# A change to a kernel

A Trainium2 kernel in raw Bass. Each change is traced through the code before it is run; then its result is given, and at the end why.

## The inputs

From the reference program:

~~~python
kernel_name = 'mk_vit_tower_cls_d1_tok_img1024_r4_1972a4'
~~~

The reference program's inputs, by name, type and shape:

~~~text
x: float32 [32, 64, 256, 4]
cls_tok: float32 [1, 1, 256]
L0_tok_Wq_w: float32 [64, 64]
L0_tok_Wq_b: float32 [64]
L0_tok_Wk_w: float32 [64, 64]
L0_tok_Wk_b: float32 [64]
L0_tok_Wv_w: float32 [64, 64]
L0_tok_Wv_b: float32 [64]
L0_tok_w_bias: float32 [256, 256]
L0_tok_out_w: float32 [256, 256]
L0_tok_out_b: float32 [256]
L0_tok_ln_g: float32 [256]
L0_tok_ln_b: float32 [256]
L0_tok_local_mask: bool [256, 256]
L0_attn_Wq: float32 [256, 256]
L0_attn_Wkv: float32 [256, 1280]
L0_attn_Wout: float32 [1024, 256]
L0_ffn_g1: float32 [256]
L0_ffn_Wq: float32 [256, 256]
L0_ffn_Wdkv: float32 [256, 128]
L0_ffn_Wuk: float32 [128, 256]
L0_ffn_Wuv: float32 [128, 256]
L0_ffn_Wo: float32 [256, 256]
L0_ffn_g2: float32 [256]
L0_ffn_gate_w: float32 [256, 8]
L0_ffn_w1: float32 [8, 256, 512]
L0_ffn_w2: float32 [8, 512, 256]
~~~

## The kernel

This version passes the check below. Parts that the changes do not touch are left out, as marked.

~~~python
from contextlib import ExitStack
import numpy as np
import concourse.bass as bass
from concourse import mybir
class Names:
    pass
F32 = mybir.dt.float32
F32R = mybir.dt.float32r
BF16 = mybir.dt.bfloat16
U8 = mybir.dt.uint8
I32 = mybir.dt.int32
U32 = mybir.dt.uint32
# ... lines 13 to 15 left out
P = 128
F, L, H = 64, 256, 4
MODEL = F * H
KT = MODEL // P
LT = L // P
SEQ = L + 1
HEADS, DK, DV = 16, 16, 64
PAIRS = HEADS // 2
GROUPS = HEADS // 4
QCOLS = L + 2
# ... lines 26 to 32 stand in the diff
MASKED = -1e30
CROWS = 80
ROOT_GUESS = 0x5F3759DF
ROOT_STEPS = 12
TINY = 1e-36
def sbuf(nc, ctx, name, shape, dt=F32):
    return ctx.enter_context(nc.sbuf_tensor(name, shape, dt))
# ... lines 40 to 42 left out
def sems(nc, ctx, *names):
    held = [nc.alloc_semaphore(n) for n in names]
    ctx.callback(release, nc, held)
    return held
def power(pool, out, x, exponent):
    e = exponent[0:out.shape[0], :]
    while len(e.shape) < len(out.shape):
        e = e.unsqueeze(len(e.shape))
    return pool.tensor_tensor(out, x, e.to_broadcast(list(out.shape)), ALU.pow)
def load_constants(nc, v, a):
    with ExitStack() as ctx:
# ... lines 54 to 76 left out
        sums = sbuf(nc, ctx, "c_sums", [P, 5, HEADS])
# ... lines 78 to 82 left out
        ps = ctx.enter_context(nc.psum_tensor("ps0", [P, 8, 512], F32))
        (zeroed, tables, ld_bd, ld_w, ld_mask, ld_bias, ld_cls, all_rows, mask_f, wb_ready, wbT, bias_split,
         cls_stats, cls_norm, cls_T, cls_Tc, cls_proj, cls_sq, cls_ss, cls_rn, cls_unit, cls_vb, cls_mul, cls_sum,
         cls_pair, cls_step, cls_v, identr, cls_lift, cls_rstd, powers, wv_high, ew_done) = sems(
# ... lines 87 to 92 left out
        def _(sp):
# ... lines 94 to 110 left out
            for hh in range(2):
                rows = slice(hh * F, (hh + 1) * F)
# ... lines 113 to 133 left out
        def _(pool):
# ... lines 135 to 150 left out
            pool.affine_select(out=v.ident[:], in_=v.ident[:], compare_op=ALU.not_equal, fill=1.0, base=0,
                               pattern=[[-1, P]], channel_multiplier=1).then_inc(tables, 1)
# ... lines 153 to 155 left out
            pool.affine_select(out=v.causal_q[:], in_=v.causal_q[:], compare_op=ALU.is_ge, fill=MASKED, base=0,
                               pattern=[[0, 2], [-1, P]], channel_multiplier=1).then_inc(tables, 1)
            pool.affine_select(out=v.causal_k[:], in_=v.causal_k[:], compare_op=ALU.is_ge, fill=MASKED, base=1,
                               pattern=[[-1, 2], [1, P + 1]], channel_multiplier=-1).then_inc(tables, 1)
            for r in range(3):
                pool.affine_select(out=mask80[:], in_=mask80[:], compare_op=ALU.not_equal, fill=1.0, base=-32 * r,
                                   pattern=[[-1, HEADS], [0, DV]], channel_multiplier=1).then_inc(tables, 1)
# ... lines 163 to 185 left out
        def _(act):
# ... lines 187 to 201 left out
        def _(dve):
# ... lines 203 to 301 left out
        def _(pe):
# ... lines 303 to 327 left out
def mixer_and_attention(nc, v, a, nb):
    with ExitStack() as ctx:
# ... lines 330 to 343 left out
        xh = sbuf(nc, ctx, "xh", [P, KT, L], F32R)
        xl = sbuf(nc, ctx, "xl", [P, KT, L], F32R)
# ... lines 346 to 386 left out
        ps = ctx.enter_context(nc.psum_tensor("psA", [P, 8, 512], F32))
# ... lines 388 to 398 left out
        (sim_done, relu_done, prob_done, av_done, o_copied, o_sq, o_ss, ss_done, cleared) = sems(
            nc, ctx, "sim_done", "relu_done", "prob_done", "av_done", "o_copied", "o_sq", "o_ss", "ss_done", "cleared")
# ... lines 401 to 411 left out
        VPIECES = ((0, 0, 4), (0, 1, 5), (1, 0, 7), (1, 1, 4))
# ... lines 413 to 425 left out
        def _(sp):
# ... lines 427 to 476 left out
            with sp.Fori(1, nb - 3) as i:
                done, at, now = sp.snap(i - 1), sp.snap(i + 3), sp.snap(i + 1)
# ... lines 479 to 495 left out
        def _(pool):
# ... lines 497 to 555 left out
        def _(act):
# ... lines 557 to 658 left out
        def _(dve):
# ... lines 660 to 668 left out
            def tokens(j):
# ... lines 670 to 731 left out
            def value_sums(j, n):
                t, half, _ = VPIECES[n]
# ... lines 734 to 904 left out
        def _(pe):
# ... lines 906 to 1176 left out
def class_tokens(nc, v, a, nb):
    NP = PAIRS * nb
    NT = NP // P
    with ExitStack() as ctx:
# ... lines 1181 to 1188 left out
        on = sbuf(nc, ctx, "b_on", [P, PAIRS, nb])
# ... lines 1190 to 1202 left out
        base = sbuf(nc, ctx, "b_base", [nb, MODEL])
        ps = ctx.enter_context(nc.psum_tensor("psB", [P, 8, 512], F32))
# ... lines 1205 to 1215 left out
        def _(sp):
# ... lines 1217 to 1219 left out
            rows = a.bs[0:nb * SEQ].rearrange("(n s) d -> n s d", s=SEQ)[:, 0, :]
# ... lines 1221 to 1224 left out
        def _(pool):
# ... lines 1226 to 1241 left out
            pool.affine_select(out=v.lower[:], in_=v.lower[:], compare_op=ALU.is_gt, fill=0.0, base=0,
                               pattern=[[1, NEXP], [-1, NEXP]], channel_multiplier=0)
            pool.affine_select(out=v.earlier[:], in_=v.earlier[:], compare_op=ALU.is_gt, fill=0.0, base=0,
                               pattern=[[1, P]], channel_multiplier=-1)
        @block.scalar
        def _(act):
# ... lines 1248 to 1253 left out
        def _(dve):
# ... lines 1255 to 1299 left out
        def _(pe):
# ... lines 1301 to 1335 left out
def latent_attention(nc, v, a, nb):
    with ExitStack() as ctx:
# ... lines 1338 to 1350 left out
        cT = sbuf(nc, ctx, "m_cT", [P, SEQ])
# ... lines 1352 to 1355 left out
        own = sbuf(nc, ctx, "m_own", [P, GROUPS, 4])
        ownp = sbuf(nc, ctx, "m_ownp", [P, GROUPS, 4])
        add = sbuf(nc, ctx, "m_add", [P, 2, LT, 4, DK + 1])
# ... lines 1359 to 1364 left out
        on = sbuf(nc, ctx, "m_on", [P, LT, MODEL])
        oT = sbuf(nc, ctx, "m_oT", [P, KT, L])
        x = sbuf(nc, ctx, "m_x", [P, LT, MODEL])
        base = sbuf(nc, ctx, "m_base", [P, LT, MODEL])
        pad = a.bs.shape[0] - nb * SEQ
        zparts = max(n for n in range(1, P + 1) if pad % n == 0)
        zrow = sbuf(nc, ctx, "m_zrow", [P, pad // zparts * MODEL])
# ... lines 1372 to 1379 stand in the diff
        gt = sbuf(nc, ctx, "r_gt", [P, LT, NEXP, NEXP])
        eqm = sbuf(nc, ctx, "r_eqm", [P, LT, NEXP, NEXP])
        rank = sbuf(nc, ctx, "r_rank", [P, LT, NEXP])
# ... lines 1383 to 1387 left out
        ex = sbuf(nc, ctx, "r_ex", [P, LT])
        es = sbuf(nc, ctx, "r_es", [P, LT])
# ... lines 1390 to 1392 left out
        ps = ctx.enter_context(nc.psum_tensor("psC", [P, 8, 512], F32))
        w_loaded, idle_row, idle_clear = sems(nc, ctx, "m_w_loaded", "m_idle_row", "m_idle_clear")
        (pad_done, preset, h2_loaded, vl_done, stored, ln_stats, rooted, y_done, kept, hn_done, hn_T, hT_done, lat_done,
         cT_done, k_done, k_copied, v_done, v_copied, q_done, q_copied, kcls_done, pool_step) = sems(
# ... lines 1397 to 1399 left out
        (s_done, max_done, nm_done, qx_done, t_done, own_done, own_exp, exp_done, vl_ready, pv_done, o_copied, back_done,
         rec_done, on_done, on_turned, oT_done, wo_done, x_done, base_done, add_done, ow_done) = sems(
# ... lines 1402 to 1404 left out
        (x_sq, rms, r_rooted, z_done, z_copied, z_turned, zT_done, lg_done, lg_read, rank_step, ranked, chosen, eb_done,
         ex_done, counted, placed, slot_step, gate_step, slots, rows_out) = sems(
# ... lines 1407 to 1412 left out
        def need(eng, sem, n):
            if not isinstance(n, int) or n > 0:
                eng.wait_ge(sem, n)
# ... lines 1416 to 1428 left out
        def _(sp):
            def load_h2(j, d, loaded):
                need(sp, h2_loaded, loaded)
                sp.dma_start(h2[:, d].rearrange("p t n -> p (t n)"),
                             a.hs[bass.ds(j, 1)].rearrange("n p m -> p (n m)")).then_inc(h2_loaded, 16)
            def results(i, done):
                sp.wait_ge(base_done, done)
                sp.dma_start(bs_rows[bass.ds(i, 1)].rearrange("n (t p) d -> p (n t) d", p=P),
                             base[:]).then_inc(stored, 16)
            def sample(i, d, before, behind):
                at = (i, i + 2, i - 1, 2 * i + 2, 16 * i + 32)
                if not isinstance(i, int):
                    at = [sp.snap(n) for n in at]
                now, two, back, kept_at, h2_at = at
# ... lines 1443 to 1445 left out
                if before:
                    results(back, now)
            def last(i, d):
                results(i, i + 1)
            w1_rows = a.w1.rearrange("e (k p) n -> p (e k) n", p=P)
            w2_rows = a.w2.rearrange("e (m p) d -> p (e m) d", p=P)
            w1_raw = v.w1raw[:].rearrange("p e (k n) -> p (e k) n", k=KT)
            w2_raw = v.w2raw[:].rearrange("p e (m d) -> p (e m) d", m=MT)
            n_parts = NEXP * KT
            turns = (nb - 6) // 2
            def load_weights(n):
                two = 2 * n if isinstance(n, int) else sp.snap(2 * n)
                sp.dma_start(w1_raw[:, bass.ds(n, 1)], w1_rows[:, bass.ds(n, 1)]).then_inc(w_loaded, 16)
                sp.dma_start(w2_raw[:, bass.ds(two, 2)], w2_rows[:, bass.ds(two, 2)]).then_inc(w_loaded, 16)
            sp.wait_ge(pad_done, 1)
            sp.dma_start(a.bs[nb * SEQ:nb * SEQ + pad].rearrange("(p r) d -> p (r d)", p=zparts),
# ... lines 1462 to 1471 stand in the diff
                    load_weights(turns + i)
            with sp.Fori(0, turns) as n:
                sample(2 * n + 3, 1, 3, 2)
# ... lines 1475 to 1480 left out
            sp.wait_ge(idle_clear, 16 * (v.idle_rows // P))
# ... lines 1482 to 1484 left out
        def _(pool):
# ... lines 1486 to 1488 left out
            def keep(j, d):
                need(pool, base_done, j - 1)
                pool.wait_ge(y_done, LT * j + LT)
                pool.sem_inc(pool_step, 1)
# ... lines 1493 to 1497 left out
            def token_copy(i, e):
                pool.wait_ge(z_done, LT * i)
                pool.sem_inc(pool_step, 1)
                pool.tensor_copy(tn[:, e, 1, :, 0:MODEL], tn[:, e, 0, :, 0:MODEL]).then_inc(z_copied, 1)
                for s in range(2):
                    pool.tensor_copy(tn[:, e, s, :, MODEL + 1],
                                     v.token[:, bass.ds(i - 1, 1)].rearrange("p a t -> p (a t)")).then_inc(z_copied, 1)
            def scatter(i, d, pieces=range(2 * LT)):
                first = isinstance(i, int) and i == 2
                rows = slice(0, nb if first else P)
                pool.wait_ge(z_copied, 3 * i - 3)
                pool.wait_ge(slots, i - 1)
                if first:
                    pool.wait_ge(idle_clear, 16 * (v.idle_rows // P))
                for n in [n for n in pieces if not first or n < 2]:
# ... lines 1513 to 1515 left out
                    pool.sem_inc(pool_step, 1)
                    pool.indirect_dma_start(
                        v.xg, bass.IndirectOffsetOnAxis(ap=idx[rows, d, s, t:t + 1], axis=0),
                        tn[rows, d, s, t], None).then_inc(rows_out, 16)
# ... lines 1520 to 1542 left out
            pool.memset(nm[:], 0.0).then_inc(preset, 1)
            pool.memset(both[:], 0.0).then_inc(preset, 1)
            pool.memset(vlast[:, :, :, DK:DK + 1], 1.0).then_inc(preset, 1)
# ... lines 1546 to 1554 stand in the diff
            samples(pool, sample, last)
            pool.wait_ge(rows_out, sent(nb - 2) + 32)
        @block.scalar
        def _(act):
            def copy_turned(j):
                act.wait_ge(hn_T, j + 1)
                act.activation(hT[:], ps[:, BA, :].rearrange("p (k n) -> p k n", k=KT), ACT.Copy).then_inc(hT_done, 1)
            def copy_latent(j):
                act.wait_ge(lat_done, j + 1)
                act.activation(cT[:, 1:SEQ], ps[:, BA, 0:L], ACT.Copy).then_inc(cT_done, 1)
# ... lines 1565 to 1570 left out
            def copy_queries(j, d, c):
                act.wait_ge(q_done, 2 * j + c + 1)
                for b in range(2):
                    act.activation(qT[:, d, 2 * c + b, :], ps[:, (BA, BB)[c], 0:L], ACT.Copy,
                                   scale=v.half[:, b:b + 1]).then_inc(q_copied, 1)
            def copy_values(j, d):
                act.wait_ge(v_done, j + 1)
                act.activation(V[:, d, :, :, 0:DK], ps[:, BA, :].rearrange("p (t h d) -> p t h d", t=LT, d=DK),
                               ACT.Copy).then_inc(v_copied, 1)
            def copy_output(i, g):
                act.wait_ge(pv_done, 4 * i + g + 1)
                act.activation(oa[:, g % 2, :], ps[:, OB + g % 2, 0:L], ACT.Copy).then_inc(o_copied, 1)
            def copy_turned_output(i):
                act.wait_ge(on_turned, i + 1)
                act.activation(oT[:], ps[:, BB, :].rearrange("p (k n) -> p k n", k=KT), ACT.Copy).then_inc(oT_done, 1)
            def powers(i, g):
                act.wait_ge(own_done, 4 * i + g + 1)
                act.activation(ownp[:, g], own[:, g], ACT.Exp).then_inc(own_exp, 1)
# ... lines 1589 to 1592 left out
            def token_squares(i, rows):
                need(act, x_done, i)
                need(act, rms, i)
                for t in range(LT):
                    act.activation(rsq[:, t], rows[:, t], ACT.Square, accum_out=ms[:, 0, t:t + 1]).then_inc(x_sq, 1)
            def copy_turned_tokens(i):
                act.wait_ge(z_turned, i)
                need(act, lg_done, LT * i - LT)
                act.activation(zT[:], ps[:, BA, :].rearrange("p (k n) -> p k n", k=KT), ACT.Copy).then_inc(zT_done, 1)
            def gate_powers(i):
                act.wait_ge(eb_done, i - 1)
                need(act, slots, i - 2)
                act.activation(ex[:], eb[:], ACT.Exp).then_inc(ex_done, 1)
# ... lines 1606 to 1652 left out
        def _(dve):
# ... lines 1654 to 1745 left out
            def choose(i):
# ... lines 1747 to 1749 left out
                other = lg[:].unsqueeze(2).to_broadcast([P, LT, NEXP, NEXP])
# ... lines 1751 to 1856 left out
        def _(pe):
# ... lines 1858 to 1928 left out
            def scores(i, d, g):
# ... lines 1930 to 1939 left out
                for t in (1, 0):
                    cols, keys_t = (slice(0, SEQ), SEQ) if t else (slice(SEQ, SEQ + 1 + P), 1 + P)
                    for h in range(4):
                        rows = slice(32 * h, 32 * h + 32)
# ... lines 1944 to 1961 left out
            def lowered_scores(i, d, g):
                pe.wait_ge(qx_done, 4 * i + g + 1)
                for t in range(LT):
                    for h in range(4):
                        rows = slice(32 * h, 32 * h + 32)
# ... lines 1967 to 2002 left out
            def output(i, t):
                pe.wait_ge(oT_done, i + 1)
                for k in range(KT):
                    last = pe.matmul(ps[:, BB, t * MODEL:(t + 1) * MODEL], oT[:, k, t * P:(t + 1) * P], v.wo[:, k, :],
                                     start=k == 0, stop=k == KT - 1, skip_group_check=True)
                last.then_inc(wo_done, 1)
# ... lines 2009 to 2053 left out
            def last(i, d):
# ... lines 2055 to 2060 left out
                for t in range(LT):
                    output(i, t)
# ... lines 2063 to 2076 left out
def load_experts(nc, v, a):
    with ExitStack() as ctx:
        n_tab = v.tile_no.shape[1]
        spare = v.w1raw[:].rearrange("p e n -> p (e n)")
        used = 0
        def table(n, *dims, dt=F32):
            nonlocal used
            flat = spare[0:1, used:used + n]
            used += n
            flat = flat if dt is F32 else flat.bitcast(dt)
            return flat.rearrange("p (a b) -> p a b", b=dims[0]) if dims else flat
        rows, tiles, ends, skip = (table(NEXP) for _ in range(4))
# ... lines 2089 to 2102 stand in the diff
        unsent = [(v.last_fill, 2), (v.last_fill, 3)] + [(1 - v.last_fill, n) for n in range(2 * LT)]
        fill = v.fill[0:1, v.last_fill]
        def low_part(eng, n):
            h, l, raw, e = parts[n]
            eng.wait_ge(hi_done, n + 1)
            return eng.tensor_tensor(l[:, e], raw[:, e], h[:, e].bitcast(F32), ALU.subtract)
        @block.sync
        def _(sp):
            sp.wait_ge(misc, 6)
# ... lines 2112 to 2120 stand in the diff
                act.activation(h[:, e], raw[:, e], ACT.Copy).then_inc(hi_done, 1)
# ... lines 2122 to 2135 stand in the diff
                               pattern=[[-1, P]], channel_multiplier=1)
            for n, (d, piece) in enumerate(unsent):
                t, s = piece // 2, piece % 2
                if n:
                    pool.wait_ge(rows_out, 16 * n)
                pool.sem_inc(out_step, 1)
                pool.indirect_dma_start(v.xg, bass.IndirectOffsetOnAxis(ap=v.idx[:, d, s, t:t + 1], axis=0),
# ... lines 2143 to 2146 left out
        def _(dve):
            dve.tensor_copy(tail[:], fill).then_inc(tails, 1)
            for n in range(spent):
                low_part(dve, n).then_inc(spent_done, 1)
            dve.wait_ge(spent_done, spent)
            dve.wait_ge(misc, 6)
# ... lines 2153 to 2168 stand in the diff
            dve.tensor_tensor(past, b.unsqueeze(2).to_broadcast([1, n_tab, NEXP]),
                              ends.unsqueeze(1).to_broadcast([1, n_tab, NEXP]), ALU.is_ge).then_inc(step, 1)
            dve.wait_ge(step, 9)
            dve.tensor_tensor(moved, past, skip.unsqueeze(1).to_broadcast([1, n_tab, NEXP]),
                              ALU.mult).then_inc(step, 1)
            dve.tensor_reduce(expert, past, AX.X, ALU.add).then_inc(step, 1)
            dve.wait_ge(step, 10)
            dve.tensor_reduce(row, moved, AX.X, ALU.add).then_inc(step, 1)
# ... lines 2177 to 2227 stand in the diff
                load(b, b % XD)
            with sp.Fori(0, (n_tiles - 1) // XD) as i:
                for d in range(XD):
                    sp.wait_ge(x_lo, XD * i + d + 4)
                    load(sp.snap(XD * i + d + XD + 3), (d + 3) % XD)
            n_loads = n_tiles - 1 + XD + 3
            for d in range(XD):
                sp.wait_ge(x_loaded[d], 16 * ((n_loads + XD - 1 - d) // XD))
# ... lines 2236 to 2380 stand in the diff
    v.wvl = sbuf(nc, ctx, "wvl", [P, KT, 1024], F32R)
    v.wkv_bd = sbuf(nc, ctx, "wkv_bd", [P, 2 * P])
    v.wq_bd = sbuf(nc, ctx, "wq_bd", [P, P])
# ... lines 2384 to 2396 left out
def front_stages(nc, v, a, nb, held):
    with ExitStack() as ctx:
# ... lines 2399 to 2430 left out
        v.w1raw, v.w2raw, v.tn, v.idx = [
            held.enter_context(nc.sbuf_tensor(name, shape, dt, side="right"))
            for name, shape, dt in (("w1raw", [P, NEXP, KT * HID], F32), ("w2raw", [P, NEXP, KT * HID], F32),
                                    ("tn", [P, 2, 2, LT, ROW], F32), ("idx", [P, 2, 2, LT], U32))]
        class_tokens(nc, v, a, nb)
        latent_attention(nc, v, a, nb)
def build(nc, a, out):
# ... lines 2438 to 2450 stand in the diff
    v.xg = nc.dram_tensor("xg", (NEXP * v.rows_e + v.idle_rows, ROW), F32, kind="Internal").ap()
    with ExitStack() as ctx:
        v.fill = sbuf(nc, ctx, "fill", [P, 2, NEXP])
        with ExitStack() as held:
# ... lines 2455 to 2466 stand in the diff
        experts(nc, v, out)
def kernel(**inputs):
    import concourse.bacc as bacc
# ... lines 2470 to 2473 left out
    arrays = {
# ... lines 2475 to 2481 left out
        "wqk": np.concatenate([g["L0_attn_Wq"], wk], axis=1), "wv": wv, "wout": g["L0_attn_Wout"],
        "g1": g["L0_ffn_g1"].reshape(1, MODEL), "ffn_wq": g["L0_ffn_Wq"], "wdkv": g["L0_ffn_Wdkv"],
        "wukv": np.concatenate([g["L0_ffn_Wuk"], g["L0_ffn_Wuv"]], axis=1), "wo": g["L0_ffn_Wo"],
        "g2": g["L0_ffn_g2"].reshape(1, MODEL), "gate_w": g["L0_ffn_gate_w"], "w1": g["L0_ffn_w1"],
        "w2": g["L0_ffn_w2"],
    }
    nb = g["x"].shape[0]
    rows = -(-nb * SEQ // CHUNK) * CHUNK
# ... lines 2490 to 2520 left out
    a.w1 = args["w1"]
    a.w2 = args["w2"]
    a.xs = nc.dram_tensor("xs", (rows, MODEL), F32, kind="Internal").ap()
    a.bs = nc.dram_tensor("bs", (rows, MODEL), F32, kind="Internal").ap()
# ... lines 2525 to 2527 left out
    out = nc.dram_tensor("out_rows", (rows, MODEL), F32, kind="ExternalOutput").ap()
# ... lines 2529 to 2531 left out
~~~

## The check

Each version is built for the chip and then run in the instruction-level simulator with its race detector on. The run must end, and the outputs must be finite and agree with the reference within bounds. A version can fail by a data race, a semaphore race, a deadlock, NaN or inf, wrong values, a read of memory that it has not written, or a refusal by the build. The simulator fills memory that was never written with NaN and refuses most reads of bytes that still belong to an earlier tile. The race detector takes semaphore waits and drains, with what follows from them, as order. Queue order serves between TensorE's matmuls and transposes, except in the row-tile case below; on another engine it does not order a compute instruction's write after an earlier compute instruction's read, whatever the distance. It also counts as data races, when nothing orders them, two engines on one PSUM bank and 32-partition quadrant, reads included; two matmuls from different row tiles of one tiling mode into one bank and quadrant; and two Pool instructions in which different Q7 cores both read or both write the same 16 partitions, the cores being counted from each operand's start partition. A wait on an engine's compute instruction covers its earlier compute instructions. Most reads of SBUF or PSUM bytes last written under another tensor's name are refused, padding included.

## Change 1, to the kernel above

~~~diff
--- before.py
+++ after.py
@@ -26,7 +26,7 @@
 KCOLS = L + 4
 NEXP, HID = 8, 512
 MT = HID // P
-TOKT, TOKW = 5, 128
+TILE = 2 * P
 CHUNK = 66 * P
 ROW = MODEL + 2
 LN_EPS, RMS_EPS, L2_EPS = 1e-5, 1e-6, 1e-12
@@ -1372,8 +1372,8 @@
         rsq = sbuf(nc, ctx, "r_sq", [P, LT, MODEL])
         ms = sbuf(nc, ctx, "r_ms", [P, 3, LT])
         tn, idx = v.tn, v.idx
-        idle_no = sbuf(nc, ctx, "m_idle_no", [P, 1], I32)
-        idle_rows = sbuf(nc, ctx, "m_idle_rows", [P, ROW])
+        idle_no = sbuf(nc, ctx, "m_idle_no", [P, TILE // P], I32)
+        idle_rows = sbuf(nc, ctx, "m_idle_rows", [P, TILE // P, ROW])
         zT = sbuf(nc, ctx, "r_zT", [P, KT, L])
         lg = sbuf(nc, ctx, "r_lg", [P, LT, NEXP])
         mx = sbuf(nc, ctx, "r_mx", [P, LT])
@@ -1462,10 +1462,10 @@
                          zrow[0:zparts, 0:pad // zparts * MODEL]).then_inc(stored, 16)
             load_h2(0, 0, 0)
             load_h2(1, 1, 16)
-            sp.wait_ge(idle_row, 2)
+            sp.wait_ge(idle_row, 3)
             for n in range(v.idle_rows // P):
                 r = NEXP * v.rows_e + n * P
-                sp.dma_start(v.xg[r:r + P], idle_rows[:]).then_inc(idle_clear, 16)
+                sp.dma_start(v.xg[r:r + P], idle_rows[:, n % (TILE // P)]).then_inc(idle_clear, 16)
             for i in range(3):
                 sample(i, i % 2, i, 2)
                 if turns + i < n_parts:
@@ -1546,9 +1546,11 @@
             pool.memset(add[:], 0.0).then_inc(preset, 1)
             pool.memset(zrow[:], 0.0).then_inc(pad_done, 1)
             pool.memset(idle_rows[:], 0.0)
-            pool.iota(idle_no[:], pattern=[[0, 1]], base=v.out_rows - P, channel_multiplier=1).then_inc(idle_row, 1)
+            pool.iota(idle_no[:], pattern=[[P, TILE // P]], base=v.no_token, channel_multiplier=1).then_inc(idle_row, 1)
             pool.wait_ge(idle_row, 1)
-            pool.tensor_copy(idle_rows[:, MODEL + 1:MODEL + 2], idle_no[:]).then_inc(idle_row, 1)
+            pool.iota(idle_no[v.spare:P, 1:2], pattern=[[0, 1]], base=v.no_token, channel_multiplier=1).then_inc(idle_row, 1)
+            pool.wait_ge(idle_row, 2)
+            pool.tensor_copy(idle_rows[:, :, MODEL + 1], idle_no[:]).then_inc(idle_row, 1)
             roots(0)
             keep(0, 0)
             roots(1)
@@ -2089,14 +2091,13 @@
         up, tiles_i = (table(NEXP, dt=I32) for _ in range(2))
         sums = table(NEXP * NEXP, NEXP)
         past, moved = (table(n_tab * NEXP, NEXP) for _ in range(2))
-        b, expert, row, free, other, idle_tile, until = (table(n_tab) for _ in range(7))
-        after, pairs_before = (table(n_tab, dt=I32) for _ in range(2))
+        b, expert, row, other, begun, idle_tile, until = (table(n_tab) for _ in range(7))
         spent = -(-used // (KT * HID))
         tail = sbuf(nc, ctx, "p_tail", [1, NEXP], I32)
-        last_no = sbuf(nc, ctx, "last_no", [P, 1], I32)
+        last_no = sbuf(nc, ctx, "last_no", [P, TILE // P], I32)
         hi_done, spent_done, rows_out, out_step, misc = sems(nc, ctx, "w_hi", "w_spent", "p_rows_out", "p_out_step",
                                                              "d_misc")
-        step, wait_step, tails, cleared = sems(nc, ctx, "p_step", "p_wait_step", "p_tails", "p_cleared")
+        step, wait_step, numbered, tails, cleared = sems(nc, ctx, "p_step", "p_wait_step", "p_numbered", "p_tails", "p_cleared")
         block = ctx.enter_context(nc.Block())
         parts = [(v.w1h, v.w1l, v.w1raw, e) for e in range(NEXP)] + [(v.w2h, v.w2l, v.w2raw, e) for e in range(NEXP)]
         by_pool = (6, 8, 10, 12, 14)
@@ -2112,9 +2113,10 @@
             sp.wait_ge(tails, 1)
             sp.wait_ge(rows_out, 16 * len(unsent))
             for ex in range(NEXP):
-                r = sp.value_load(tail[0:1, ex:ex + 1], min_val=ex * v.rows_e, max_val=(ex + 1) * v.rows_e - P)
-                sp.dma_start(v.xg[bass.ds(r, P)], v.zeros[:]).then_inc(cleared, 16)
-            sp.wait_ge(cleared, 16 * NEXP)
+                r = sp.value_load(tail[0:1, ex:ex + 1], min_val=ex * v.rows_e, max_val=(ex + 1) * v.rows_e - TILE)
+                for h in range(TILE // P):
+                    sp.dma_start(v.xg[bass.ds(sp.snap(r + h * P), P)], v.zeros[:, h]).then_inc(cleared, 16)
+            sp.wait_ge(cleared, 16 * NEXP * (TILE // P))
         @block.scalar
         def _(act):
             for h, _, raw, e in parts:
@@ -2122,14 +2124,16 @@
         @block.gpsimd
         def _(pool):
             pool.memset(v.zeros[:], 0.0).then_inc(misc, 1)
-            pool.iota(last_no[:], pattern=[[0, 1]], base=v.out_rows - P, channel_multiplier=1).then_inc(misc, 1)
+            pool.iota(last_no[:], pattern=[[P, TILE // P]], base=v.no_token, channel_multiplier=1).then_inc(misc, 1)
             for e in range(NEXP):
                 pool.memset(v.region[:, e:e + 1], float(e * v.rows_e))
             pool.iota(v.tile_no[:], pattern=[[1, v.tile_no.shape[1]]], base=0, channel_multiplier=0)
             pool.memset(v.upto[:], 1.0).then_inc(misc, 1)
             pool.memset(v.identd[:], 0.0).then_inc(misc, 1)
             pool.wait_ge(misc, 4)
-            pool.tensor_copy(v.zeros[:, MODEL + 1:MODEL + 2], last_no[:]).then_inc(misc, 2)
+            pool.iota(last_no[v.spare:P, 1:2], pattern=[[0, 1]], base=v.no_token, channel_multiplier=1).then_inc(numbered, 1)
+            pool.wait_ge(numbered, 1)
+            pool.tensor_copy(v.zeros[:, :, MODEL + 1], last_no[:]).then_inc(misc, 2)
             pool.affine_select(out=v.upto[:], in_=v.upto[:], compare_op=ALU.is_ge, fill=0.0, base=0,
                                pattern=[[1, NEXP], [-1, NEXP]], channel_multiplier=0).then_inc(misc, 1)
             pool.affine_select(out=v.identd[:], in_=v.identd[:], compare_op=ALU.not_equal, fill=1.0, base=0,
@@ -2153,16 +2157,16 @@
             dve.tensor_tensor(rows, fill, v.region[0:1, :], ALU.subtract).then_inc(step, 1)
             dve.tensor_copy(b, v.tile_no[:]).then_inc(step, 1)
             dve.wait_ge(step, 1)
-            dve.tensor_scalar(up, rows, float(P - 1), None, ALU.add).then_inc(step, 1)
+            dve.tensor_scalar(up, rows, float(TILE - 1), None, ALU.add).then_inc(step, 1)
             dve.wait_ge(step, 3)
-            dve.tensor_scalar(tiles_i, up, 7, None, ALU.logical_shift_right).then_inc(step, 1)
+            dve.tensor_scalar(tiles_i, up, 8, None, ALU.logical_shift_right).then_inc(step, 1)
             dve.wait_ge(step, 4)
             dve.tensor_copy(tiles, tiles_i).then_inc(step, 1)
             dve.wait_ge(step, 5)
             dve.wait_ge(misc, 7)
             dve.tensor_tensor(sums, tiles.unsqueeze(1).to_broadcast([1, NEXP, NEXP]), v.upto[0:1],
                               ALU.mult).then_inc(step, 1)
-            dve.tensor_scalar(skip, tiles, -float(P), float(v.rows_e), ALU.mult, ALU.add).then_inc(step, 1)
+            dve.tensor_scalar(skip, tiles, -float(TILE), float(v.rows_e), ALU.mult, ALU.add).then_inc(step, 1)
             dve.wait_ge(step, 6)
             dve.tensor_reduce(ends, sums, AX.X, ALU.add).then_inc(step, 1)
             dve.wait_ge(step, 8)
@@ -2177,51 +2181,59 @@
             dve.wait_ge(step, 11)
             dve.tensor_scalar(v.tile_e[:], expert, float(NEXP - 1), None, ALU.min).then_inc(step, 1)
             dve.wait_ge(step, 12)
-            dve.scalar_tensor_tensor(v.tile_row[:], b, float(P), row, ALU.mult, ALU.add).then_inc(step, 1)
-            dve.tensor_scalar(after, b, 1.0, None, ALU.add).then_inc(wait_step, 1)
-            dve.tensor_tensor(other[:, 1:n_tab], expert[:, 1:n_tab], expert[:, 0:n_tab - 1],
+            dve.scalar_tensor_tensor(v.tile_row[:], b, float(TILE), row, ALU.mult, ALU.add).then_inc(step, 1)
+            dve.tensor_scalar(begun, b, 16.0, None, ALU.mult).then_inc(wait_step, 1)
+            dve.tensor_tensor(other[:, 0:n_tab - 1], expert[:, 1:n_tab], expert[:, 0:n_tab - 1],
                               ALU.not_equal).then_inc(wait_step, 1)
             dve.tensor_scalar(idle_tile, expert, float(NEXP), None, ALU.is_ge).then_inc(wait_step, 1)
-            dve.wait_ge(wait_step, 1)
-            dve.tensor_scalar(pairs_before, after, 1, None, ALU.logical_shift_right).then_inc(wait_step, 1)
             dve.wait_ge(wait_step, 3)
-            dve.tensor_tensor(other[:, 1:n_tab], other[:, 1:n_tab], idle_tile[:, 1:n_tab], ALU.max).then_inc(wait_step, 1)
+            dve.tensor_tensor(other[:, 0:n_tab - 1], other[:, 0:n_tab - 1], idle_tile[:, 0:n_tab - 1],
+                              ALU.max).then_inc(wait_step, 1)
             dve.wait_ge(wait_step, 4)
-            dve.tensor_scalar(free, pairs_before, 16.0, -16.0, ALU.mult, ALU.add).then_inc(wait_step, 1)
-            dve.wait_ge(wait_step, 6)
-            dve.scalar_tensor_tensor(until[:, 1:n_tab], other[:, 1:n_tab], 16.0, free[:, 1:n_tab], ALU.mult,
+            dve.scalar_tensor_tensor(v.half_wait[:, 0:n_tab - 1], other[:, 0:n_tab - 1], 16.0, begun[:, 0:n_tab - 1],
+                                     ALU.mult, ALU.add)
+            dve.scalar_tensor_tensor(until[:, 1:n_tab], other[:, 0:n_tab - 1], 16.0, begun[:, 0:n_tab - 1], ALU.mult,
                                      ALU.add).then_inc(wait_step, 1)
-            dve.wait_ge(wait_step, 7)
+            dve.wait_ge(wait_step, 5)
             dve.tensor_scalar(v.tile_wait[:, 1:n_tab], until[:, 1:n_tab], 16.0, None, ALU.max)
             for n in range(spent, len(parts)):
                 if n not in by_pool:
                     low_part(dve, n)
 def experts(nc, v, out):
     with ExitStack() as ctx:
-        XD = 4
-        x = sbuf(nc, ctx, "e_x", [P, XD, ROW])
-        meta = sbuf(nc, ctx, "e_meta", [P, XD, 2])
-        xh = sbuf(nc, ctx, "e_xh", [P, 2, KT, P], F32R)
-        xl = sbuf(nc, ctx, "e_xl", [P, 2, KT, P], F32R)
-        S = sbuf(nc, ctx, "e_S", [P, 2, HID])
-        sh = sbuf(nc, ctx, "e_sh", [P, 2, MT, P], F32R)
-        sl = sbuf(nc, ctx, "e_sl", [P, 2, MT, P], F32R)
-        y = sbuf(nc, ctx, "e_y", [P, XD, MODEL])
-        dest = sbuf(nc, ctx, "e_dest", [P, XD], U32)
+        XD, HT = 4, TILE // P
+        x = sbuf(nc, ctx, "e_x", [P, XD, HT, ROW])
+        meta = sbuf(nc, ctx, "e_meta", [P, XD, HT, 2])
+        xh = sbuf(nc, ctx, "e_xh", [P, 2, KT, TILE], F32R)
+        xl = sbuf(nc, ctx, "e_xl", [P, 2, KT, TILE], F32R)
+        S = sbuf(nc, ctx, "e_S", [P, 2, MT, TILE])
+        sh = sbuf(nc, ctx, "e_sh", [P, 2, MT, TILE], F32R)
+        sl = sbuf(nc, ctx, "e_sl", [P, 2, MT, TILE], F32R)
+        w1 = sbuf(nc, ctx, "e_w1", [P, 2, 2, KT * HID], F32R)
+        y = sbuf(nc, ctx, "e_y", [P, XD, HT, MODEL])
+        dest = sbuf(nc, ctx, "e_dest", [P, XD, HT], U32)
         ps = ctx.enter_context(nc.psum_tensor("psE", [P, 8, 512], F32))
         x_loaded = sems(nc, ctx, *[f"e_x{d}" for d in range(XD)])
-        x_T, x_hi, x_lo, hid_done, silu_done, s_T, s_hi, s_lo, w2_done, y_done, y_free, y_clear, added0, added1 = sems(
-            nc, ctx, "e_x_T", "e_x_hi", "e_x_lo", "e_hid", "e_silu", "e_s_T", "e_s_hi", "e_s_lo", "e_w2", "e_y",
-            "e_y_free", "e_y_clear", "e_added0", "e_added1")
+        x_T, x_hi, x_lo, hid_done, silu_done, s_hi, s_lo, w2_done, y_done, y_free, y_step, added0, added1, w1_high, w1_low = sems(
+            nc, ctx, "e_x_T", "e_x_hi", "e_x_lo", "e_hid", "e_silu", "e_s_hi", "e_s_lo", "e_w2", "e_y",
+            "e_y_free", "e_y_step", "e_added0", "e_added1", "e_w1_high", "e_w1_low")
         block = ctx.enter_context(nc.Block())
         n_tiles = v.n_tiles
-        top = v.xg.shape[0] - P
-        HB, SB, XB, YB = 0, 2, 4, 6
+        top = v.xg.shape[0] - TILE
+        def registers(eng, name):
+            return [eng.alloc_register(f"expert_{name}{n}") for n in range(XD)]
+        def read_experts(eng, regs, at):
+            eng.load(regs, v.tile_e[0:1, bass.ds(at, XD)])
+        def known(eng, reg):
+            return eng.snap(reg, min_val=0, max_val=NEXP - 1)
+        def part(w, e, c, n):
+            return w[:, bass.ds(e, 1), c:c + n].rearrange("p a n -> p (a n)")
+        HB, XB, YB = 0, 4, 6
         @block.sync
         def _(sp):
             def load(b, d):
                 row = sp.value_load(v.tile_row[0:1, bass.ds(b, 1)], min_val=0, max_val=top)
-                sp.dma_start(x[:, d], v.xg[bass.ds(row, P)]).then_inc(x_loaded[d], 16)
+                sp.dma_start(x[:, d], v.xg[bass.ds(row, TILE)].rearrange("(h p) c -> p h c", p=P)).then_inc(x_loaded[d], 16)
             for b in range(XD + 3):
                 if b >= XD:
                     sp.wait_ge(x_lo, b - XD + 1)
@@ -2236,145 +2248,159 @@
         @block.gpsimd
         def _(pool):
             def add_rows(b, n):
-                added, beside = (added1, added0) if b % 2 else (added0, added1)
+                until = 16
                 if b:
-                    until = pool.value_load(v.tile_wait[0:1, bass.ds(n, 1)], min_val=16, max_val=8 * n_tiles + 16)
-                pool.wait_ge(y_done, n + 1)
-                if b >= 2:
-                    pool.wait_ge(added, 8 * (n - b % 2))
+                    begin = pool.value_load(v.tile_wait[0:1, bass.ds(n, 1)], min_val=16, max_val=16 * n_tiles)
+                    until = pool.value_load(v.half_wait[0:1, bass.ds(n, 1)], min_val=16, max_val=16 * n_tiles)
+                pool.wait_ge(y_done, HT * n + 1)
+                if b:
+                    pool.wait_ge(added0, begin)
+                    pool.wait_ge(added1, begin)
                     pool.sem_inc(y_free, 1)
-                if b:
-                    pool.wait_ge(beside, until)
-                    pool.sem_inc(y_clear, 1)
-                pool.indirect_dma_start(out, bass.IndirectOffsetOnAxis(ap=dest[:, b % XD:b % XD + 1], axis=0),
-                                        y[:, b % XD], None, compute_op=ALU.add).then_inc(added, 16)
-            pool.sem_inc(y_free, XD)
-            turns = (n_tiles - 2) // XD
+                for h, added in enumerate((added0, added1)):
+                    if h:
+                        pool.wait_ge(y_done, HT * n + 2)
+                        pool.wait_ge(added0, until)
+                        pool.sem_inc(y_step, 1)
+                    pool.indirect_dma_start(out, bass.IndirectOffsetOnAxis(ap=dest[:, b % XD, h:h + 1], axis=0),
+                                            y[:, b % XD, h], None, compute_op=ALU.add).then_inc(added, 16)
+            pool.sem_inc(y_free, XD - 1)
             add_rows(0, 0)
-            add_rows(1, 1)
-            with pool.Fori(0, turns) as i:
+            with pool.Fori(0, (n_tiles - 1) // XD) as i:
                 for d in range(XD):
-                    add_rows(d + 2, XD * i + d + 2)
-            for b in range(turns * XD + 2, n_tiles):
-                add_rows(b, b)
-            pool.wait_ge(added0, 16 * ((n_tiles + 1) // 2))
-            pool.wait_ge(added1, 16 * (n_tiles // 2))
+                    add_rows(d + 1, XD * i + d + 1)
+            pool.wait_ge(added0, 16 * n_tiles)
+            pool.wait_ge(added1, 16 * n_tiles)
         @block.scalar
         def _(act):
             def x_high(d, n):
                 act.wait_ge(x_T, n)
-                act.activation(xh[:, d].rearrange("p k n -> p (k n)"), ps[:, XB + d, 0:MODEL],
-                               ACT.Copy).then_inc(x_hi, 1)
+                act.activation(xh[:, d].rearrange("p k n -> p (k n)"), ps[:, XB + d, :], ACT.Copy).then_inc(x_hi, 1)
             def silu(d, n):
-                act.wait_ge(hid_done, n)
-                act.activation(S[:, d], ps[:, HB + d, :], ACT.Silu).then_inc(silu_done, 1)
+                for c in range(2):
+                    act.wait_ge(hid_done, 2 * n - 1 + c)
+                    act.activation(S[:, d, 2 * c:2 * c + 2].rearrange("p m n -> p (m n)"), ps[:, HB + 2 * d + c, :],
+                                   ACT.Silu).then_inc(silu_done, 1)
             def s_high(d, n):
-                act.wait_ge(s_T, n)
-                act.activation(sh[:, d].rearrange("p k n -> p (k n)"), ps[:, SB + d, :], ACT.Copy).then_inc(s_hi, 1)
+                act.wait_ge(silu_done, 2 * n)
+                act.activation(sh[:, d], S[:, d], ACT.Copy).then_inc(s_hi, 1)
+            def low_weights(d, e, before):
+                if before is not None:
+                    act.wait_ge(hid_done, before)
+                act.activation(w1[:, d, 1], part(v.w1l, e, 0, KT * HID).bitcast(F32), ACT.Copy).then_inc(w1_low, 1)
+            own = registers(act, "act")
+            read_experts(act, own, 0)
             x_high(0, 1)
+            low_weights(0, known(act, own[0]), None)
             x_high(1, 2)
+            low_weights(1, known(act, own[1]), None)
             silu(0, 1)
             s_high(0, 1)
             x_high(0, 3)
-            with act.Fori(0, (n_tiles - 1) // 2) as i:
-                for d in range(2):
-                    silu(1 - d, 2 * i + d + 2)
-                    s_high(1 - d, 2 * i + d + 2)
-                    x_high(1 - d, 2 * i + d + 4)
+            low_weights(0, known(act, own[2]), 2)
+            with act.Fori(0, (n_tiles - 1) // XD) as i:
+                read_experts(act, own, act.snap(XD * i + 3))
+                es = [known(act, r) for r in own]
+                for d in range(XD):
+                    silu((d + 1) % 2, XD * i + d + 2)
+                    s_high((d + 1) % 2, XD * i + d + 2)
+                    x_high((d + 1) % 2, XD * i + d + 4)
+                    low_weights((d + 1) % 2, es[d], 2 * XD * i + 2 * d + 4)
         @block.vector
         def _(dve):
             def x_low(b, n):
                 d = b % 2
                 dve.wait_ge(x_hi, n)
-                dve.tensor_copy(meta[:, b % XD], x[:, b % XD, MODEL:ROW])
-                dve.tensor_tensor(xl[:, d].rearrange("p k n -> p (k n)"), ps[:, XB + d, 0:MODEL],
+                dve.tensor_copy(meta[:, b % XD], x[:, b % XD, :, MODEL:ROW])
+                dve.tensor_tensor(xl[:, d].rearrange("p k n -> p (k n)"), ps[:, XB + d, :],
                                   xh[:, d].rearrange("p k n -> p (k n)").bitcast(F32), ALU.subtract).then_inc(x_lo, 1)
             def s_low(d, n):
                 dve.wait_ge(s_hi, n)
-                dve.tensor_tensor(sl[:, d].rearrange("p k n -> p (k n)"), ps[:, SB + d, :],
-                                  sh[:, d].rearrange("p k n -> p (k n)").bitcast(F32), ALU.subtract).then_inc(s_lo, 1)
+                dve.tensor_tensor(sl[:, d], S[:, d], sh[:, d].bitcast(F32), ALU.subtract).then_inc(s_lo, 1)
             def take(b, n):
                 d, r = b % 2, b % XD
                 dve.wait_ge(w2_done, n)
                 dve.wait_ge(y_free, n)
-                dve.tensor_copy(dest[:, r:r + 1], meta[:, b % XD, 1:2])
-                dve.tensor_scalar(y[:, r], ps[:, YB + d, 0:MODEL], meta[:, b % XD, 0:1], None,
-                                  ALU.mult).then_inc(y_done, 1)
+                dve.tensor_copy(dest[:, r], meta[:, r, :, 1])
+                for h in range(HT):
+                    dve.tensor_scalar(y[:, r, h], ps[:, YB + d, h * MODEL:(h + 1) * MODEL], meta[:, r, h, 0:1], None,
+                                      ALU.mult).then_inc(y_done, 1)
+            def high_weights(d, e, before):
+                if before is not None:
+                    dve.wait_ge(hid_done, before)
+                dve.tensor_copy(w1[:, d, 0], part(v.w1h, e, 0, KT * HID).bitcast(F32)).then_inc(w1_high, 1)
+            own = registers(dve, "dve")
+            read_experts(dve, own, 0)
             x_low(0, 1)
+            high_weights(0, known(dve, own[0]), None)
             x_low(1, 2)
+            high_weights(1, known(dve, own[1]), None)
             s_low(0, 1)
             x_low(2, 3)
+            high_weights(0, known(dve, own[2]), 2)
             with dve.Fori(0, (n_tiles - 1) // XD) as i:
+                read_experts(dve, own, dve.snap(XD * i + 3))
+                es = [known(dve, r) for r in own]
                 for d in range(XD):
+                    s_low((d + 1) % 2, XD * i + d + 2)
                     take(d, XD * i + d + 1)
-                    s_low((d + 1) % 2, XD * i + d + 2)
+                    dve.wait_ge(y_done, HT * (XD * i + d) + 1)
                     x_low(d + 3, XD * i + d + 4)
+                    high_weights((d + 1) % 2, es[d], 2 * XD * i + 2 * d + 4)
             take(n_tiles - 1, n_tiles)
         @block.tensor
         def _(pe):
-            now = [pe.alloc_register(f"expert_now{n}") for n in range(XD)]
-            ahead = [pe.alloc_register(f"expert_next{n}") for n in range(XD)]
-            def read_experts(regs, at):
-                pe.load(regs, v.tile_e[0:1, bass.ds(at, XD)])
-            def part(w, e, c, n):
-                return w[:, bass.ds(e, 1), c:c + n].rearrange("p a n -> p (a n)")
+            now, ahead = registers(pe, "now"), registers(pe, "next")
             def turn_x(b):
                 for k in range(KT):
-                    last = pe.transpose(ps[:, XB + b % 2, k * P:(k + 1) * P], x[:, b % XD, k * P:(k + 1) * P],
-                                        v.identd[:])
+                    for h in range(HT):
+                        at = k * TILE + h * P
+                        last = pe.transpose(ps[:, XB + b % 2, at:at + P], x[:, b % XD, h, k * P:(k + 1) * P], v.identd[:])
                 last.then_inc(x_T, 1)
-            def hidden(d, e):
-                for k in range(KT):
-                    c = k * HID
-                    pe.matmul(ps[:, HB + d, :], xh[:, d, k], part(v.w1h, e, c, HID), start=k == 0, stop=False)
-                    pe.matmul(ps[:, HB + d, :], xh[:, d, k], part(v.w1l, e, c, HID), start=False, stop=False)
-                    last = pe.matmul(ps[:, HB + d, :], xl[:, d, k], part(v.w1h, e, c, HID), start=False,
-                                     stop=k == KT - 1)
-                last.then_inc(hid_done, 1)
-            def turn_s(d):
+            def hidden(d, n):
+                pe.wait_ge(x_lo, n)
+                pe.wait_ge(w1_high, n)
+                pe.wait_ge(w1_low, n)
                 for m in range(MT):
-                    last = pe.transpose(ps[:, SB + d, m * P:(m + 1) * P], S[:, d, m * P:(m + 1) * P], v.identd[:])
-                last.then_inc(s_T, 1)
+                    rows = ps[:, HB + 2 * d + m // 2, m % 2 * TILE:(m % 2 + 1) * TILE]
+                    for k in range(KT):
+                        c = k * HID + m * P
+                        pe.matmul(rows, w1[:, d, 0, c:c + P], xh[:, d, k], start=k == 0, stop=False)
+                        pe.matmul(rows, w1[:, d, 1, c:c + P], xh[:, d, k], start=False, stop=False)
+                        last = pe.matmul(rows, w1[:, d, 0, c:c + P], xl[:, d, k], start=False, stop=k == KT - 1)
+                    if m % 2:
+                        last.then_inc(hid_done, 1)
             def output(d, e, lows):
-                pe.wait_ge(s_hi, lows)
-                for m in range(MT):
-                    c = m * MODEL
-                    pe.matmul(ps[:, YB + d, 0:MODEL], sh[:, d, m], part(v.w2h, e, c, MODEL), start=m == 0, stop=False)
-                    pe.matmul(ps[:, YB + d, 0:MODEL], sh[:, d, m], part(v.w2l, e, c, MODEL), start=False, stop=False)
                 pe.wait_ge(s_lo, lows)
-                for m in range(MT):
-                    last = pe.matmul(ps[:, YB + d, 0:MODEL], sl[:, d, m], part(v.w2h, e, m * MODEL, MODEL),
-                                     start=False, stop=m == MT - 1)
+                for h in range(HT):
+                    rows = slice(h * P, (h + 1) * P)
+                    sums = ps[:, YB + d, h * MODEL:(h + 1) * MODEL]
+                    for m in range(MT):
+                        c = m * MODEL
+                        pe.matmul(sums, sh[:, d, m, rows], part(v.w2h, e, c, MODEL), start=m == 0, stop=False)
+                        pe.matmul(sums, sh[:, d, m, rows], part(v.w2l, e, c, MODEL), start=False, stop=False)
+                        last = pe.matmul(sums, sl[:, d, m, rows], part(v.w2h, e, c, MODEL), start=False,
+                                         stop=m == MT - 1)
                 last.then_inc(w2_done, 1)
-            def known(reg):
-                return pe.snap(reg, min_val=0, max_val=NEXP - 1)
-            read_experts(now, 0)
+            read_experts(pe, now, 0)
             for b in range(2):
                 pe.wait_ge(x_loaded[b], 16)
                 turn_x(b)
-            pe.wait_ge(x_lo, 1)
-            hidden(0, known(now[0]))
-            pe.wait_ge(silu_done, 1)
-            turn_s(0)
+            hidden(0, 1)
             pe.wait_ge(x_loaded[2], 16)
             turn_x(2)
             with pe.Fori(0, (n_tiles - 1) // XD) as i:
-                es = [known(r) for r in now]
+                es = [known(pe, r) for r in now]
                 for d in range(XD):
-                    pe.wait_ge(x_lo, XD * i + d + 2)
-                    if d == XD - 1:
-                        es.append(known(ahead[0]))
-                    hidden((d + 1) % 2, es[d + 1])
+                    hidden((d + 1) % 2, XD * i + d + 2)
                     if d == XD - 2:
-                        read_experts(ahead, pe.snap(XD * i + XD))
+                        read_experts(pe, ahead, pe.snap(XD * i + XD))
                     output(d % 2, es[d], XD * i + d + 1)
-                    pe.wait_ge(silu_done, XD * i + d + 2)
-                    turn_s((d + 1) % 2)
                     pe.wait_ge(x_loaded[(d + 3) % XD], 16 * i + (16 if d == 0 else 32))
                     turn_x(d + 3)
                 for have, new in zip(now, ahead):
                     pe.reg_mov(have, new)
-            output((n_tiles - 1) % 2, known(now[0]), n_tiles)
+            output((n_tiles - 1) % 2, known(pe, now[0]), n_tiles)
 def first_weights(nc, ctx, v):
     v.wqk = sbuf(nc, ctx, "wqk", [P, KT, 512])
     v.wvh = sbuf(nc, ctx, "wvh", [P, KT, 1024], F32R)
@@ -2438,13 +2464,14 @@
     nb = a.x.shape[0]
     a.bs = out
     v = Names()
-    v.groups = nb * SEQ // (TOKT * P) + 1
     tokens = nb * SEQ
     v.out_rows = out.shape[0]
-    v.rows_e = -(-tokens // P) * P + P
-    v.n_tiles = 2 * v.groups * TOKT + NEXP - 1
+    v.no_token = tokens
+    v.spare = v.out_rows - tokens - P
+    v.rows_e = -(-tokens // TILE) * TILE + TILE
+    v.n_tiles = -(-((2 * tokens + NEXP * (TILE - 1)) // TILE - 1) // 4) * 4 + 1
     n_tab = v.n_tiles - 1 + 8
-    v.idle_rows = (n_tab - 2 * tokens // P) * P
+    v.idle_rows = (n_tab - 2 * tokens // TILE) * TILE
     v.last_fill = (nb + 1) % 2
     v.kparts = nc.dram_tensor("kparts", (KT, 2, 2, P // 2, L), F32, kind="Internal").ap()
     v.qparts = nc.dram_tensor("qparts", (KT, 2, 3, P // 2, L), F32, kind="Internal").ap()
@@ -2455,12 +2482,13 @@
             front_stages(nc, v, a, nb, held)
             v.identd = sbuf(nc, ctx, "identd", [P, P])
             v.upto = sbuf(nc, ctx, "upto", [P, NEXP, NEXP])
-            v.zeros = sbuf(nc, ctx, "zeros", [P, ROW])
+            v.zeros = sbuf(nc, ctx, "zeros", [P, TILE // P, ROW])
             v.region = sbuf(nc, ctx, "region", [P, NEXP])
             v.tile_no = sbuf(nc, ctx, "tile_no", [1, n_tab], I32)
+            v.tile_wait = sbuf(nc, ctx, "tile_wait", [1, n_tab], I32)
+            v.half_wait = sbuf(nc, ctx, "half_wait", [1, n_tab], I32)
             v.tile_e = sbuf(nc, ctx, "tile_e", [1, n_tab], I32)
             v.tile_row = sbuf(nc, ctx, "tile_row", [1, n_tab], I32)
-            v.tile_wait = sbuf(nc, ctx, "tile_wait", [1, n_tab], I32)
             v.w1h, v.w1l, v.w2h, v.w2l = [sbuf(nc, ctx, n, [P, NEXP, KT * HID], F32R)
                                           for n in ("w1h", "w1l", "w2h", "w2l")]
             load_experts(nc, v, a)
~~~

### Trace

1. The diff, hunk by hunk.
   - `TILE = 2 * P` replaces TOKT and TOKW.
   - `idle_no` and `idle_rows` widen to two halves. The idle stores select `n % 2`, and `idle_row` now reaches 3.
   - `load_experts`: I32 scratch removed, `last_no` widened, semaphore `numbered` added, tails cleared in two halves, shift 8, new `half_wait`.
   - `experts`: 256-row tiles. Banks are HB 0-3, XB 4-5, YB 6-7. There is a `w1` staging buffer, and register loads on ACT and DVE. `added0`/`added1` now go by half instead of by tile parity.
   - `build`: `no_token`, `spare`, `rows_e`, `n_tiles`, `idle_rows`, `tile_wait` moved, `half_wait` added.

2. Sizes. `NT = NP // P` with NP = 8·nb, and CHUNK = 8448 is just above 32·257 = 8224, so nb = 32 is taken. Then out_rows = 8448, spare = 8448 − 8224 − 128 = 96 and rows_e = 33·256 + 256 = 8704. (16448 + 2040)//256 − 1 = 71 rounds to 72, so n_tiles = 73, n_tab = 80 and idle_rows = (80 − 64)·256 = 4096. The loop count 72/4 = 18 is whole.

3. Idle numbers. Column 0 holds 8224+p. Column 1 holds 8352+p for p < 96, and the second iota puts 8224..8255 on partitions 96-127. Does the rewrite race with the first iota? `pool.wait_ge(idle_row, 1)` stands between, and `wait_ge(idle_row, 2)` precedes the copy. In `load_experts`, misc 4 and `numbered` do the same. The largest index is 8447, inside out_rows. The 256-long sequence has period 224, so any 128-row half has unique indices. The two halves can share rows, which step 9 takes up.

4. Table arithmetic. Rows + 255 shifted by 8 gives tiles, and `skip` uses 256. The last table row, b = 79, starts at 79·256 + 8·8704 − 256·T. With T at least 65 that is 14·256 past the expert regions, and its end is 15·256 ≤ 4096. Loads reach tile 4·17+3+7 = 78 < 80. Expert reads reach 68+3+3 = 74. `half_wait` is written for 0..78 and read for 1..72. `tile_wait` is written from 1. Both are read only in the later block. This closes.

5. Space in `experts`: x 8256, meta 64, xh+xl 8192, S+sh+sl 24576, w1 16384, y 8192, dest 32, in all 65696. Weights 131072 and small tables about 4528 give 201296 of about 208 KiB. In `load_experts`, the raw weights 65536 + tn 8256 + idx 32 + weights 131072 + about 4570 is about 209466. That fits by about 3.5 KB on the printed names, and the net change is small: zeros +1032, the tables −704.

6. PSUM and weights. Does hidden(t+3) overwrite HB banks before silu(t+1) reads them? It waits `w1_low` t+4, whose instruction follows silu(t+1) on ACT. Does turn_x(t+3) overwrite XB under x_low(t+1)? PE passed x_lo ≥ t+2 in hidden(t+1). YB: output(t+2) waits s_lo t+3, and that s_low follows take(t) on DVE. `w1` slot reuse waits hid_done 2(t+2), the end of hidden(t+1). Two column groups share a bank, but each finishes before the next `start`, and the PSUM page of the Trainium skill says such a start clears bits, not data. All of this closes.

7. DVE and ACT buffers. silu(t+3) writes S after hidden(t+3), which waited for x_low(t+3), issued after s_low(t+1) read S. s_high(t+1) rewrites sh after silu(t+1). That silu followed hidden(t+1), which PE issues after output(t−1), so the last reader is done. x_low writes meta slot (t+3)%4, last read by take(t−1), and `y_done` 2t+1 covers that. No cycle appears: iteration t needs only x_hi, hid_done and s_lo that PE produces in order.

8. y slots. `y_free` begins at 3, and add_rows(n) brings it to 3+n after `begin`. take(m) needs m+1, hence add_rows(m−2) past its waits, hence tile m−4 finished, provided those waits mean what they count. The slot distance 4 is exact.

9. The add semaphores. With other = 0, tile_wait[n] = 16(n−1) and half_wait[n] = 16n; with other = 1 each is 16 more. So last and idle tiles order their two halves, and the next tile waits for everything. Counts are consistent: added0 holds 16(n+1) after tile n's first half.

10. Which increments can meet these waits? Take tiles 1, 2, 3 of one expert, all other = 0.
   - Tile 1 half 0 is issued after added0 ≥ 16 at the earliest. Half 1 waits `added0, until` = 16.
   - Tile 2 half 0 waits begin = 16 on both semaphores, which is already possible with tile 1 half 0 still in flight. It is issued, and adds up to 16 on added0.
   - Tile 2 half 1 then waits added0 ≥ 32. In flight on added0 are tile 1 half 0 (16→32) and tile 2 half 0 (32→48). Eight increments of each meet 32 with neither finished.
   - Tile 3 half 0 waits added1 ≥ 32, with tile 1 half 1 and tile 2 half 1 both outstanding. The same mixture meets it.

11. Does something else order them? Both DMAs leave the Pool queue, but the DMA page of the Trainium skill says transfers on one queue are not ordered in completion, and warns that with two DMAs in flight on one semaphore a wait can pass through the later one's early increments. The intervening y_done waits come from DVE, and take(2) depends on y_free = 3 only. `sem_inc(y_step, 1)` has no waiter.

12. Contrast with the removed lines: `pool.wait_ge(added, 8 * (n - b % 2))` made each parity semaphore complete before its next DMA, so one transfer was outstanding per semaphore. That guard went away with the parity scheme. x keeps one semaphore per slot, and `load_h2` waits for the previous load. The middle trip, tile 40 of a long expert, repeats the pattern with 16·40. With about 16448 assignments over 8 experts, runs of several tiles occur.

13. Weighing. Shapes, banks, table bounds and engine handshakes close. The open fault is that two in-flight accumulating DMAs share added0, and likewise added1, while a wait asks for the first one's count. It recurs for nearly every non-final tile. If the simulator posts a queue's increments in order, the numbers would still come out right, which leaves some chance of a pass. The forecast is a semaphore race.

Verdict before the run: it fails with a semaphore race (chance of passing: 38 in 100).

### Result

The version failed with a semaphore race.

~~~text
SemaphoreRace: Pool (I-8564) waits for semaphore $115 e_added0 >= 32, which can be met by Pool (I-8514) (incremented it to 32) and also by Pool (I-8559) (incremented it to 48): on hardware the wait may pass after either.
~~~

## Trying a fix

Step 10 found this fault. I-8514 fits tile 1's first half, raising `e_added0` to 32, and I-8559 tile 2's, raising it to 48; both are in flight at the wait for 32. Each half's DMA must follow the previous one on its semaphore; `added1` needs the same.

~~~diff
--- before.py
+++ after.py
@@ -2255,5 +2255,5 @@
                 pool.wait_ge(y_done, HT * n + 1)
                 if b:
-                    pool.wait_ge(added0, begin)
+                    pool.wait_ge(added0, 16 * n)
                     pool.wait_ge(added1, begin)
                     pool.sem_inc(y_free, 1)
@@ -2262,4 +2262,6 @@
                         pool.wait_ge(y_done, HT * n + 2)
                         pool.wait_ge(added0, until)
+                        if b:
+                            pool.wait_ge(added1, 16 * n)
                         pool.sem_inc(y_step, 1)
                     pool.indirect_dma_start(out, bass.IndirectOffsetOnAxis(ap=dest[:, b % XD, h:h + 1], axis=0),
~~~

Tile n's DMA on each semaphore now follows all 16·n earlier increments there, so a later increment cannot stand in for a counted one. `begin` never exceeds 16·n, so its wait on `added0` is subsumed; its wait on `added1` still separates experts. Every awaited DMA is already issued, so no cycle arises, and `y_free` comes no earlier. The main risk is a second fault hidden in the new tile pipeline. Chance of passing: 83 in 100.

The patched version passed the check.

The run confirms the patch under the checker; the patched version was not run on a chip. It cures the fault: each of the two semaphores now has at most one add outstanding. Given up is the overlap of equal halves of successive tiles within an expert. Different halves may still overlap, and 256-row tiles stay.

## Why change 1 failed

A wait for at least a count is safe against an uncounted increment if that increment is ordered after the wait or after the increments counted. The Trainium skill's DMA page advises one semaphore per in-flight slot, which also avoids the mixture. Before the change, `pool.wait_ge(added, 8 * (n - b % 2))` gave that order.

A chip is exposed as well (not run). The reported wait is mainly pacing within an expert, but the equally ambiguous `begin` waits release `y_free`, so `take` may overwrite a `y` slot that an unfinished DMA is reading.

The trace in hindsight. Step 10 decided it, and step 12 found the lost guard. Step 4 is false: "Expert reads reach 68+3+3 = 74". The tensor engine's `read_experts(pe, ahead, pe.snap(XD * i + XD))` at i = 17 reads 72 to 75, still below 80. Step 11 is false in "depends on y_free = 3 only": `take` also waits for `w2_done`, which does not order the adds. Step 7 is false in "x_hi, hid_done and s_lo that PE produces in order": the scalar engine raises `x_hi` and the vector engine raises `s_lo`; of the three, PE raises only `hid_done`. Step 9's 16(n−1) for `tile_wait` misses the floor of 16 at n = 1, which step 10 uses. Step 2 took nb = 32 by inference. The result settles step 13's doubt about increments in queue order: the checker does not credit it. The similar race on `added1` was not reported; the patched version closes it with a wait on that semaphore before each second half after tile 0.

To carry over. When a change regroups which DMAs increment a semaphore, check that no wait's count can be reached with increments of a later DMA that is already issued on it and not ordered after the counted increments, and see what the removed wait for the previous full count was guarding.
